# Pooled channel attention block followed by a top-two mixture-of-experts feed-forward layer

A Trainium2 kernel in raw Bass, and a series of changes to it. Each change is traced through the code, then its result is given.

The kernel runs a layer norm, a pooled convolutional channel attention, a second layer norm, and a four-expert feed-forward layer that keeps two experts per token. The feed-forward part walks 2304 tokens in six chunks of 384; each chunk has six passes, in which the tensor engine forms two hidden tiles, the scalar engine applies GELU, the vector engine (with the scalar engine on some passes) splits the result into a high and a low part, and the second product follows two passes later. PSUM banks are reused along the way: `x2` tiles lie in banks 2 to 7, the transposed normalised chunks in banks 0 and 3 to 7, then hidden tiles in 0 to 3, expert outputs in 4 and 5, and gate values in 6 and 7. Idle matmuls of a zeroed tile fill gaps on the tensor queue. Every engine has its own instruction stream, and semaphores with explicit counts order the streams against each other.

## The inputs

The reference program's inputs, by name, type and shape:

~~~text
x: float32 [1, 96, 48, 48]
L0_conv_w_qkv: float32 [288, 96]
L0_conv_b_qkv: float32 [288]
L0_conv_w_dw: float32 [288, 1, 3, 3]
L0_conv_b_dw: float32 [288]
L0_conv_w_proj: float32 [96, 96]
L0_conv_b_proj: float32 [96]
L0_conv_temperature: float32 [8, 1, 1]
L0_conv_a1: float32 [1]
L0_conv_a2: float32 [1]
L0_conv_a3: float32 [1]
L0_conv_a4: float32 [1]
L0_ffn_gate_w: float32 [96, 4]
L0_ffn_gate_b: float32 [4]
L0_ffn_w1: float32 [4, 96, 384]
L0_ffn_b1: float32 [4, 384]
L0_ffn_w2: float32 [4, 384, 96]
L0_ffn_b2: float32 [4, 96]
~~~

## The kernel

This version passes the check below. Parts that the changes do not touch are left out, as marked.

~~~python
import concourse.bass as bass
from concourse import mybir
from contextlib import ExitStack
F32 = mybir.dt.float32
F32R = mybir.dt.float32r
BF16 = mybir.dt.bfloat16
I32 = mybir.dt.int32
ALU = mybir.AluOpType
ACT = mybir.ActivationFunctionType
AX = mybir.AxisListType
C = 96
IMG = 48
TOK = IMG * IMG
POOL = IMG // 2
PIX = POOL * POOL
PAD = POOL + 2
HEADS = 8
DH = C // HEADS
KEEP = (DH // 2, DH * 2 // 3, DH * 3 // 4, DH * 4 // 5)
E = 4
HID = 4 * C
HT = HID // 128
NH = E * HT
CH = 384
NCH = TOK // CH
TPC = CH // 128
NT = TOK // 128
HALF = NCH // 2
NPAIR = NH // 2
LAG = 2
IDLE = (29, 4, 0, 0, 14, 0, 16, 0)
TURNS_IN_FIRST = ((1, 2), (3,), (4, 5), (), (), ())
IDLE_CHUNKS = ((0, 0, 0, 0, 0, 0), (0, 0, 0, 0, 0, 0))
IDLE_TURN = ((0, 3, 3, 0, 0, 0), (0, 2, 2, 0, 0, 0))
SECOND_CHUNK = {3: ((0, 0), (0, 1), (0, 2)), 4: ((0, 3), (1, 0), (1, 1))}
HIGH_BY_SCALAR = ((1,), (0, 2), (1, 3, 5))
TURN_GATES_AT = 2
LN_GROUPS = ((0, 3, 6), (0, 1, 3, 6))
BY_SCALAR = (1, 4)
QKV_BANKS = (0, 1, 2, 3, 6, 7)
TURN_AT = 4
HB = 3
BANK = 512
TB = PIX // C
HP = PIX // 2
P_QKV = 0
P_PROJ = P_QKV + 3 * C
P_GATE = P_PROJ + C
P_DW = P_GATE + E
P_SPLIT = P_DW + 27
P_BDW = P_SPLIT
P_BPROJ = P_BDW + 3
P_TEMP = P_BPROJ + 1
P_A = P_TEMP + 1
P_B2 = P_A + 4
P_END = P_B2 + E
K_ID = 0
K_BLK = K_ID + 128
K_TRI = K_BLK + C
K_TRIE = K_TRI + DH * DH
K_END = K_TRIE + E * E
QKV_ORDER = [(g, c) for half in range(2) for g in (2, 1, 0) for c in range(half * HALF, (half + 1) * HALF)]
def finished(q):
    return tuple(e for e in range(E) if (HT * e + HT - 1) // 2 == q)
def gated_now(c, p):
    if is_chunk(c, 0):
        return ()
    if is_chunk(c, 1):
        return SECOND_CHUNK.get(p, ())
    if p < LAG:
        return tuple((c - 1, e) for e in finished(p - LAG + NPAIR))
    return tuple((c, e) for e in finished(p - LAG))
def high_by_scalar(c, p):
    if is_chunk(c, 0):
        return p in HIGH_BY_SCALAR[0]
    return p in HIGH_BY_SCALAR[1 if is_chunk(c, 1) else 2]
def hi_count(c, p):
    each = [NPAIR - len(done) for done in HIGH_BY_SCALAR]
    now = p + 1 - sum(high_by_scalar(c, q) for q in range(p + 1))
    if is_chunk(c, 0):
        return now
    if is_chunk(c, 1):
        return each[0] + now
    return each[0] + each[1] + (c - 2) * each[2] + now
def is_chunk(c, n):
    return isinstance(c, int) and c == n
def build(nc, x, xt, par, b1, w1, w2, const, sel, out):
    ctx = ExitStack()
    with ctx:
        def sb(name, shape, dt=F32):
            return ctx.enter_context(nc.sbuf_tensor(name, shape, dt))
        def sem(name):
            return ctx.enter_context(nc.semaphore(name))
        psum = ctx.enter_context(nc.psum_tensor("psum", [128, 8 * BANK], F32))
        def bank(b, rows=C, cols=BANK, at=0):
            return psum[0:rows, b * BANK + at:b * BANK + at + cols]
# ... lines 97 to 189 left out
        dve_chain = sem("dve_chain")
        ln = [{n: sem(f"ln{i}_{n}") for n in
               ("stats", "rstd", "by_vector", "by_scalar", "turned", "hi", "lo")} for i in range(2)]
        x2T_done = sem("x2T_done")
        gate_split = sem("gate_split")
        qkv_done, pool_done = sem("qkv_done"), sem("pool_done")
        kconv_done, k_ready = sem("kconv_done"), sem("k_ready")
# ... lines 197 to 216 left out
        def padded(g):
            return pooled[:, g * PAD * PAD:(g + 1) * PAD * PAD].rearrange("p (a b) -> p a b", b=PAD)
        def tap(g, t, r0=0, rows=POOL):
            dy, dx = divmod(t, 3)
            return padded(g)[:, r0 + dy:r0 + dy + rows, dx:dx + POOL]
        def by_tile(t):
            return t[:, :].rearrange("p (t e) -> p t e", e=E)
        def per_expert(t):
            return t[:, :].unsqueeze(2).broadcast_to([128, NT, E])
        def grid(ap):
            return ap.rearrange("p (a b) -> p a b", b=POOL)
        def turn_bank(i, c):
            if i == 0:
                return 4 + c % 2
            return 2 + c if c else 0
        def v_buffer(t):
            ap, at = (vprod, t - 7) if t >= 7 else (xnT, t - 4) if t >= 4 else (xT, t - 1)
            return ap[0:C, at * PIX:(at + 1) * PIX]
        def tap_of(t, ap, b):
            dy, dx = divmod(t, 3)
            r = b * POOL // 2 + dy
            return ap[:, :].rearrange("p (a b) -> p a b", b=PAD)[:, r:r + POOL // 2, dx:dx + POOL]
        def x2_views(b, y):
            xv = xs[:, b * TOK // 2:(b + 1) * TOK // 2].rearrange("p (a y b x) -> p y a b x", y=2, b=POOL, x=2)
            return xv[:, y], grid(pr[:, b * HP:(b + 1) * HP]).unsqueeze(3).broadcast_to([C, POOL // 2, POOL, 2])
        def cols(ap, c, n=CH):
            return ap[:, bass.ds(c * n, n)]
        @block.sync
        def _(sp):
# ... lines 246 to 251 left out
            sp.dma_start(w2s[:, :].rearrange("p (j d) -> p j d", d=C),
                         w2.rearrange("e (t p) d -> p (e t) d", p=128)).then_inc(w2_in, 16)
            with sp.Fori(0, NCH) as c:
                sp.wait_ge(acc_done, c * E + E)
                sp.dma_start(out[:, bass.ds(c * CH, CH)], cols(xs, c)).then_inc(out_done, 16)
            sp.wait_ge(out_done, 16 * NCH)
        @block.gpsimd
        def _(pool):
            def low(dst, src, hi, done):
                return pool.tensor_tensor(dst, src, hi.bitcast(F32), ALU.subtract).then_inc(done, 1)
            def split_gates():
                pool.wait_ge(ginv_done, 1)
                pool.tensor_tensor(by_tile(gate), by_tile(gate), per_expert(ginv), ALU.mult).then_inc(gchain, 1)
                part = gparts[:, :].rearrange("p (t k e) -> p t k e", k=3, e=E)
                pool.wait_ge(gchain, 1)
                pool.tensor_copy(part[:, :, 0], by_tile(gate)).then_inc(gchain, 1)
                pool.wait_ge(gchain, 2)
                pool.tensor_tensor(by_tile(gs), by_tile(gate), part[:, :, 0], ALU.subtract).then_inc(gchain, 1)
                pool.wait_ge(gchain, 3)
                pool.tensor_copy(part[:, :, 1], by_tile(gs)).then_inc(gchain, 1)
                pool.wait_ge(gchain, 4)
                pool.tensor_tensor(part[:, :, 2], by_tile(gs), part[:, :, 1], ALU.subtract).then_inc(gparts_done, 1)
# ... lines 274 to 283 left out
            def low_diagonal(t):
                w = P_DW + 9 + t
                pool.tensor_scalar(diag_lo[:, t * C:(t + 1) * C], ident[0:C, 0:C],
                                   par_lo[0:C, w:w + 1].bitcast(F32), None, ALU.mult).then_inc(diag_set, 1)
            for t in range(5):
                low_diagonal(t)
            for c in range(NCH):
                pool.wait_ge(ln[0]["hi"], c + 1)
                low(cols(xn_lo, c)[0:C], cols(xn, c), cols(xn_hi, c)[0:C], ln[0]["lo"])
            for t in range(5, 9):
                low_diagonal(t)
# ... lines 295 to 305 left out
            pool.wait_ge(w_split, 4)
            pool.wait_ge(gate_split, 1)
            low(gate_r[:, E:2 * E], pars[:, P_GATE:P_GATE + E], gate_r[:, 0:E], gate_split)
            pool.wait_ge(gate_split, 2)
            pool.wait_ge(x_in, 16)
            pool.wait_ge(proj_ready, 2)
# ... lines 312 to 321 left out
            pool.wait_ge(sel_set, 2)
            for c in range(NCH):
                pool.wait_ge(ln[1]["hi"], c + 1)
                low(cols(xn_lo, c)[0:C], cols(xn, c), cols(xn_hi, c)[0:C], ln[1]["lo"])
            pool.wait_ge(ln[1]["lo"], NCH)
            split_gates()
            for c in range(NCH):
                for e in range(E):
                    pool.wait_ge(y_gated, c * E + e + 1)
# ... lines 331 to 334 left out
        def _(act):
# ... lines 336 to 343 left out
            act.activation(par_hi[:, :], pars[:, 0:P_SPLIT], ACT.Copy).then_inc(par_split, 1)
            act.activation(gate_r[:, 0:E], pars[:, P_GATE:P_GATE + E], ACT.Copy).then_inc(gate_split, 1)
            for t in range(9):
                w = P_DW + 9 + t
                act.activation(diag_hi[:, t * C:(t + 1) * C], ident[0:C, 0:C], ACT.Copy,
                               scale=pars[0:C, w:w + 1]).then_inc(diag_set, 1)
            def normalise(i, c, src):
                act.wait_ge(ln[i]["rstd"], sum(c >= d for d in LN_GROUPS[i]))
                for k in range(c * TPC, (c + 1) * TPC):
                    act.activation(xnT[:, k * C:(k + 1) * C], src(k), ACT.Identity, scale=seed[:, k:k + 1],
                                   bias=nmr[:, k:k + 1]).then_inc(ln[i]["by_scalar"], 1)
            def take(i, c):
                act.wait_ge(ln[i]["turned"], c + 1)
                act.activation(cols(xn_hi, c)[0:C], bank(turn_bank(i, c), cols=CH), ACT.Copy)
                act.activation(cols(xn, c), bank(turn_bank(i, c), cols=CH), ACT.Copy).then_inc(ln[i]["hi"], 1)
            for half in range(2):
                normalise(0, BY_SCALAR[half], lambda k: xT[:, k * C:(k + 1) * C])
# ... lines 361 to 366 left out
            def v_product(t):
                w = pars[0:C, P_DW + 18 + t:P_DW + 19 + t]
                if t == 0:
                    act.activation(grid(vc[:, :]), tap(2, t), ACT.Identity, scale=w,
                                   bias=pars[0:C, P_BDW + 2:P_BDW + 3]).then_inc(vprod_done, 1)
                else:
                    act.activation(grid(v_buffer(t)), tap(2, t), ACT.Copy, scale=w).then_inc(vprod_done, 1)
            act.wait_ge(pool_done, 12)
# ... lines 375 to 403 left out
            def gelu(c, p):
                act.wait_ge(l1_done, c * NPAIR + p + 1)
                if not (is_chunk(c, 0) and p < 2):
                    act.wait_ge(h_split, c * NPAIR + p - 1)
                src = psum[:, (p % 2) * 2 * BANK:(p % 2 + 1) * 2 * BANK].rearrange(
                    "p (j n) -> p j n", n=BANK)[:, :, 0:CH]
                if high_by_scalar(c, p):
                    if not (is_chunk(c, 0) and p < HB):
                        act.wait_ge(l2_done, 2 * (c * NPAIR + p - HB + 1))
                    act.activation(cols(h_hi, p % HB, 2 * CH).rearrange("p (j n) -> p j n", n=CH), src, ACT.Gelu)
                act.activation(cols(hf, p % 2, 2 * CH).rearrange("p (j n) -> p j n", n=CH), src,
                               ACT.Gelu).then_inc(gelu_done, 1)
            def gates(c, e):
                act.wait_ge(gb_done, c * E + e + 1)
                if not is_chunk(c, 0):
                    act.wait_ge(y_gated, (c - 1) * E + e + 1)
                act.activation(cols(gb, e), bank(6 + e % 2, cols=CH), ACT.Copy).then_inc(gb_copied, 1)
            def take_gates(b):
                act.wait_ge(gT_done, b + 1)
                act.activation(gateT[0:3 * E, b * 768:(b + 1) * 768],
                               psum[0:3 * E, (6 + b % 2) * BANK:(6 + b % 2) * BANK + 384].bitcast(BF16),
                               ACT.Copy).then_inc(gT_copied, 1)
            def keep_outputs(q):
                for e in finished(q):
                    act.wait_ge(l2_done, (e + 1) * HT)
                    act.activation(cols(y0, e), bank(4 + e % 2, cols=CH), ACT.Identity,
                                   bias=pars[0:C, P_B2 + e:P_B2 + e + 1]).then_inc(y0_done, 1)
            def chunk(c):
                for p in range(NPAIR):
                    gelu(c, p)
                    if is_chunk(c, 0):
                        if p == 1:
                            normalise(1, BY_SCALAR[1], x2_tile)
                        for d in TURNS_IN_FIRST[p]:
                            take(1, d)
                        if p == 4:
                            act.wait_ge(gscore_done, NCH)
                            act.activation(g8[:, :], bank(7, 128, NT * 2 * E), ACT.Copy).then_inc(gscore_copied, 1)
                        if p >= LAG:
                            keep_outputs(p - LAG)
                        if p == 4:
                            act.wait_ge(gsub_done, 1)
                            act.activation(ge[:, :], gs[:, :], ACT.Exp).then_inc(gexp_done, 1)
                    if is_chunk(c, 1):
                        if p < LAG:
                            keep_outputs(p - LAG + NPAIR)
                        if p == TURN_GATES_AT:
                            act.wait_ge(ones_set, 2)
                            take_gates(0)
                            take_gates(1)
                        if p == TURN_GATES_AT + 1:
                            take_gates(2)
                    for d, e in gated_now(c, p):
                        gates(d, e)
            chunk(0)
            chunk(1)
            with act.Fori(2, NCH) as c:
                chunk(c)
            for q in range(NPAIR - LAG, NPAIR):
                for e in finished(q):
                    gates(NCH - 1, e)
        @block.vector
        def _(dve):
            chain = [0]
            def link(ins, meanwhile=None):
                chain[0] += 1
                ins.then_inc(dve_chain, 1)
                if meanwhile:
                    meanwhile()
                dve.wait_ge(dve_chain, chain[0])
            def rsqrt(y, v, nh, t, u, meanwhile=None):
                dve.tensor_scalar(nh, v, -0.5, None, ALU.mult)
                link(dve.tensor_scalar(y.bitcast(I32), v.bitcast(I32), -0.5, 1597463007.0, ALU.mult, ALU.add),
                     meanwhile)
                link(dve.tensor_tensor(t, y, y, ALU.mult), meanwhile)
                link(dve.tensor_tensor(t, t, nh, ALU.mult), meanwhile)
                dve.scalar_tensor_tensor(y, t, 1.5, y, ALU.add, ALU.mult)
                link(dve.scalar_tensor_tensor(u, t, 1.5, t, ALU.add, ALU.mult), meanwhile)
                link(dve.scalar_tensor_tensor(t, t, 1.5, u, ALU.add, ALU.mult), meanwhile)
                link(dve.scalar_tensor_tensor(y, t, 1.5, y, ALU.add, ALU.mult), meanwhile)
                link(dve.tensor_tensor(t, y, y, ALU.mult), meanwhile)
                link(dve.tensor_tensor(t, t, nh, ALU.mult), meanwhile)
                return dve.scalar_tensor_tensor(y, t, 1.5, y, ALU.add, ALU.mult)
            def ln_vector(i, eps, src, ready):
                done = ln[i]["stats"]
                moments = mv[:, :].rearrange("p (t k) -> p t k", k=2)
                groups = [range(c * TPC, d * TPC) for c, d in zip(LN_GROUPS[i], LN_GROUPS[i][1:])]
                def statistics(k):
                    ready(k)
                    dve.bn_stats(stats[:, k * 6:(k + 1) * 6], src(k)).then_inc(done, 1)
                def normalise(k):
                    dve.tensor_scalar(xnT[:, k * C:(k + 1) * C], src(k), mv[:, 2 * k:2 * k + 1],
                                      seed[:, k:k + 1], ALU.subtract, ALU.mult).then_inc(ln[i]["by_vector"], 1)
                def by_vector(tiles):
                    return [(normalise, k) for k in tiles if k // TPC not in BY_SCALAR]
                for k in groups[0]:
                    statistics(k)
                for n, tiles in enumerate(groups):
                    z = slice(tiles[0], tiles[-1] + 1)
                    for k in tiles:
                        dve.wait_ge(done, k + 1)
                        ins = dve.bn_aggr(mv[:, 2 * k:2 * k + 2], stats[:, k * 6:(k + 1) * 6])
                    others = iter((by_vector(groups[n - 1]) if n else []) +
                                  ([(statistics, k) for k in groups[n + 1]] if n + 1 < len(groups) else []))
                    def meanwhile():
                        for work, k in others:
                            work(k)
                            break
                    link(ins, meanwhile)
                    link(dve.tensor_scalar(var[:, z], moments[:, z, 1], eps, None, ALU.add))
                    link(rsqrt(seed[:, z], var[:, z], nhalf[:, z], newton[:, z], newton2[:, z], meanwhile))
                    dve.scalar_tensor_tensor(nmr[:, z], moments[:, z, 0], -1.0, seed[:, z], ALU.mult,
                                             ALU.mult).then_inc(ln[i]["rstd"], 1)
                    for work, k in others:
                        work(k)
                for work, k in by_vector(groups[-1]):
                    work(k)
            def x_arrives(k):
                if k % (NT // 2) == 0:
                    dve.wait_ge(xt_in[k // (NT // 2)], 16)
            dve.memset(idle_b[:, :].bitcast(F32), 0.0).then_inc(idle_set, 1)
            ln_vector(0, 1e-6, lambda k: xT[:, k * C:(k + 1) * C], x_arrives)
            dve.wait_ge(ones_set, 1)
            for n, (g, c) in enumerate(QKV_ORDER):
                dve.wait_ge(qkv_done, n + 1)
                src = bank(QKV_BANKS[n % 6], cols=CH).rearrange("p (a y b x) -> p a b y x", y=2, b=POOL, x=2)
                dve.tensor_reduce(padded(g)[:, 1 + 4 * c:5 + 4 * c, 1:1 + POOL], src, AX.XY,
                                  ALU.max).then_inc(pool_done, 1)
            dve.wait_ge(pool_done, 18)
            for t in range(9):
                w = pars[0:C, P_DW + t:P_DW + t + 1]
                for b in range(2):
                    o = grid(qkc[:, b * HP:(b + 1) * HP])
                    i = tap(0, t, b * POOL // 2, POOL // 2)
                    if t == 0:
                        ins = dve.tensor_scalar(o, i, w, pars[0:C, P_BDW:P_BDW + 1], ALU.mult, ALU.add)
                    else:
                        dve.wait_ge(qtap_done, 2 * (t - 1) + b + 1)
                        ins = dve.scalar_tensor_tensor(o, i, w, o, ALU.mult, ALU.add)
                    ins.then_inc(qtap_done if t < 8 else qconv_done, 1)
            dve.wait_ge(qconv_done, 2)
            dve.wait_ge(ssq_done, 1)
            q = qkc[:, 0:PIX]
            link(dve.scalar_tensor_tensor(sqj[:, :], q, 1.0, q, ALU.mult, ALU.mult, accum_out=ssq[:, 0:1]))
            link(dve.tensor_scalar(n2[:, :], ssq[:, :], 1e-24, None, ALU.max))
            rsqrt(rnorm[:, :], n2[:, :], n2h[:, :], n2t[:, :], n2u[:, :]).then_inc(rnorm_done, 1)
            dve.wait_ge(rnorm_done, 1)
            link(dve.tensor_tensor(rqt[:, :], rnorm[:, 0:1], pars[0:C, P_TEMP:P_TEMP + 1], ALU.mult))
            dve.wait_ge(score_done, 1)
            link(dve.scalar_tensor_tensor(sq_blk[:, :], bank(0, cols=C), rqt[:, 0:1], cst[0:C, K_BLK:K_BLK + C],
                                          ALU.mult, ALU.mult))
            dve.wait_ge(rk_spread, 1)
            link(dve.tensor_tensor(sc_blk[:, :], sq_blk[:, :], bank(1, cols=C), ALU.mult))
            link(dve.tensor_reduce(sc[:, :], sc_blk[:, :].rearrange("p (h d) -> p d h", d=DH), AX.X, ALU.add))
            dve.tensor_reduce(nmax[:, :], sc[:, :], AX.X, ALU.max, negate=True).then_inc(nmax_done, 1)
            other = sc[:, :].unsqueeze(1).broadcast_to([C, DH, DH])
            own = sc[:, :].unsqueeze(2).broadcast_to([C, DH, DH])
# ... lines 561 to 588 left out
            def x2_arrives(k):
                if k % TPC == 0:
                    dve.wait_ge(x2T_done, k // TPC + 1)
            ln_vector(1, 1e-5, lambda k: bank(2 + k // TPC, 128, C, at=k % TPC * C), x2_arrives)
            def scores_less_maximum():
                dve.wait_ge(gscore_copied, 1)
                g8v = g8[:, :].rearrange("p (t k e) -> p t k e", k=2, e=E)
                link(dve.tensor_tensor(by_tile(gs), g8v[:, :, 0], g8v[:, :, 1], ALU.add))
                link(dve.tensor_reduce(gm[:, :], by_tile(gs), AX.X, ALU.max))
                dve.tensor_tensor(by_tile(gs), by_tile(gs), per_expert(gm), ALU.subtract).then_inc(gsub_done, 1)
            def compare_experts():
                dve.wait_ge(gexp_done, 1)
                link(dve.tensor_reduce(gm[:, :], by_tile(ge), AX.X, ALU.add))
                link(dve.reciprocal(gm[:, :], gm[:, :]))
                link(dve.tensor_tensor(by_tile(gs), by_tile(ge), per_expert(gm), ALU.mult))
                g4 = gcmp[:, :].rearrange("p (t i j) -> p t i j", i=E, j=E)
                other = by_tile(gs).unsqueeze(2).broadcast_to([128, NT, E, E])
                own = by_tile(gs).unsqueeze(3).broadcast_to([128, NT, E, E])
                link(dve.tensor_tensor(g4, other, own, ALU.is_gt))
                for i in range(1, E):
                    dve.tensor_tensor(g4[:, :, i, 0:i], other[:, :, i, 0:i], own[:, :, i, 0:i],
                                      ALU.is_ge).then_inc(gcompared, 1)
            def sum_chosen():
                dve.wait_ge(gcompared, E - 1)
                g4 = gcmp[:, :].rearrange("p (t i j) -> p t i j", i=E, j=E)
                link(dve.tensor_reduce(grank[:, :], g4, AX.X, ALU.add))
                link(dve.scalar_tensor_tensor(gate[:, :], grank[:, :], 2.0, gs[:, :], ALU.is_lt, ALU.mult))
                link(dve.tensor_reduce(gm[:, :], by_tile(gate), AX.X, ALU.add))
                link(dve.tensor_scalar(gm[:, :], gm[:, :], 1e-9, None, ALU.add))
                dve.reciprocal(ginv[:, :], gm[:, :]).then_inc(ginv_done, 1)
            def output(c, e):
                dve.wait_ge(gb_copied, c * E + e + 1)
                if not is_chunk(c, 0):
                    dve.wait_ge(acc_done, (c - 1) * E + e + 1)
                if is_chunk(c, 0):
                    dve.wait_ge(y0_done, e + 1)
                    dve.tensor_tensor(cols(yg, e), cols(y0, e), cols(gb, e), ALU.mult).then_inc(y_gated, 1)
                else:
                    dve.wait_ge(l2_done, c * NH + (e + 1) * HT)
                    dve.scalar_tensor_tensor(cols(yg, e), bank(4 + e % 2, cols=CH),
                                             pars[0:C, P_B2 + e:P_B2 + e + 1], cols(gb, e),
                                             ALU.add, ALU.mult).then_inc(y_gated, 1)
            def chunk(c):
                for p in range(NPAIR):
                    n = c * NPAIR + p
                    if is_chunk(c, 0) and p == 4:
                        scores_less_maximum()
                    if is_chunk(c, 0) and p == 5:
                        compare_experts()
                    dve.wait_ge(gelu_done, n + 1)
                    if not (is_chunk(c, 0) and p < HB):
                        dve.wait_ge(l2_done, 2 * (n - HB + 1))
                    h = cols(hf, p % 2, 2 * CH)
                    hi, lo = cols(h_hi, p % HB, 2 * CH), cols(h_lo, p % HB, 2 * CH)
                    if not high_by_scalar(c, p):
                        dve.tensor_copy(hi, h).then_inc(hi_copied, 1)
                        dve.wait_ge(hi_copied, hi_count(c, p))
                    dve.tensor_tensor(lo, h, hi.bitcast(F32), ALU.subtract).then_inc(h_split, 1)
                    if is_chunk(c, 0) and p == 5:
                        sum_chosen()
                    for d, e in gated_now(c, p):
                        output(d, e)
            chunk(0)
            chunk(1)
            with dve.Fori(2, NCH) as c:
                chunk(c)
            for q in range(NPAIR - LAG, NPAIR):
                for e in finished(q):
                    output(NCH - 1, e)
        @block.tensor
        def _(pe):
            def idle(n, b):
                for _ in range(n):
                    pe.matmul(bank(b, 128), idle_b[:, 0:128], idle_b[:, :], start=True, stop=True)
            def turn_back(i, c):
                if i == 0 and c >= 2:
                    pe.wait_ge(ln[i]["hi"], c - 1)
                which = "by_scalar" if c in BY_SCALAR else "by_vector"
                before = sum((d in BY_SCALAR) == (c in BY_SCALAR) for d in range(c)) * TPC
                if i == 1 and c:
                    pe.wait_ge(ln[i][which], before + TPC)
                idle(IDLE_TURN[i][c], turn_bank(i, c))
                for t in range(TPC):
                    k = c * TPC + t
                    pe.wait_ge(ln[i][which], before + t + 1)
                    ins = pe.transpose(bank(turn_bank(i, c), cols=128, at=t * 128), xnT[:, k * C:(k + 1) * C], ident)
                ins.then_inc(ln[i]["turned"], 1)
            def three(o, w_hi, w_lo, m_hi, m_lo, start=True, stop=True):
                pe.matmul(o, w_hi, m_hi, start=start, stop=False)
                pe.matmul(o, w_lo, m_hi, start=False, stop=False)
                return pe.matmul(o, w_hi, m_lo, start=False, stop=stop)
            pe.wait_ge(idle_set, 1)
            idle(IDLE[0], 3)
            pe.wait_ge(cst_in, 16)
            for n, (g, c) in enumerate(QKV_ORDER):
                if n == 0:
                    for d in range(HALF):
                        turn_back(0, d)
                    pe.wait_ge(par_split, 2)
                    pe.wait_ge(lastrow_set, 2)
                if n == TURN_AT:
                    for d in range(HALF, NCH):
                        turn_back(0, d)
                if g == 2:
                    pe.wait_ge(ln[0]["lo"], c + 1)
                if n >= 6:
                    pe.wait_ge(pool_done, n - 5)
# ... lines 696 to 712 left out
            def turn(g, b):
                for t in range(TB // 2):
                    at = g * PIX + b * HP + t * C
                    ins = pe.transpose(bank(4 + 2 * g + b, cols=C, at=t * C), qkc[:, at:at + C], ident[0:C, 0:C])
                ins.then_inc(qkT_done, 1)
            pe.wait_ge(pool_done, 18)
            for b in range(2):
                pe.wait_ge(k_ready, b + 1)
                turn(1, b)
            idle(IDLE[2], 1)
            for b in range(2):
                pe.wait_ge(qconv_done, b + 1)
                turn(0, b)
            idle(IDLE[3], 1)
            pe.wait_ge(qkT_copied, 4)
            for j in range(TB):
                ins = pe.matmul(bank(0, cols=C), qkT[:, j * C:(j + 1) * C], qkT[:, PIX + j * C:PIX + (j + 1) * C],
                                start=(j == 0), stop=(j == TB - 1))
            ins.then_inc(score_done, 1)
            idle(IDLE[7], 5)
            pe.wait_ge(rnorm_done, 1)
            pe.matmul(bank(1, cols=C), rnorm[:, 1:2].broadcast_to([C, C]), ident[0:C, 0:C],
                      start=True, stop=True).then_inc(rk_spread, 1)
            idle(IDLE[4], 5)
            pe.wait_ge(att_ready, 1)
            pe.transpose(bank(4, cols=C), att_blk[:, :], ident[0:C, 0:C]).then_inc(attT_done, 1)
            pe.wait_ge(attT_copied, 1)
            pe.wait_ge(v_ready, 8)
            for b in range(2):
                pe.matmul(bank(6 + b, cols=HP), attT[:, :], vc[:, b * HP:(b + 1) * HP],
                          start=True, stop=True).then_inc(av_done, 1)
            for b in range(2):
                pe.wait_ge(gelu_o, b + 1)
                pe.matmul(bank(b, cols=HP), pars[0:C, P_PROJ:P_PROJ + C], go[:, b * HP:(b + 1) * HP],
                          start=True, stop=True).then_inc(proj_done, 1)
            idle(IDLE[5], 2)
            for c in range(NCH):
                pe.wait_ge(x2_ready[c // HALF], 2)
                for t in range(TPC):
                    k = c * TPC + t
                    ins = pe.transpose(bank(2 + c, 128, C, at=t * C), xs[:, k * 128:(k + 1) * 128], ident[0:C, 0:C])
                ins.then_inc(x2T_done, 1)
            idle(IDLE[6], 0)
            turn_back(1, 0)
            def gate_scores(d):
                pe.wait_ge(ln[1]["lo"], d + 1)
                for k in range(d * TPC, (d + 1) * TPC):
                    w = slice(k * 128, (k + 1) * 128)
                    pe.matmul(bank(7, 128, 2 * E, at=k * 2 * E), xn_hi[:, w], gate_r[:, :], start=True, stop=False,
                              skip_group_check=True)
                    ins = pe.matmul(bank(7, 128, E, at=k * 2 * E), xn_lo[:, w], gate_r[:, 0:E], start=False,
                                    stop=True, skip_group_check=True)
                ins.then_inc(gscore_done, 1)
            def turn_gates(b):
                if b == 0:
                    pe.wait_ge(gparts_done, 1)
                    pe.wait_ge(sel_set, 2)
                if b == 2:
                    pe.wait_ge(gT_copied, 1)
                dst = psum[0:3 * E, (6 + b % 2) * BANK:(6 + b % 2) * BANK + 384].bitcast(BF16)
                for t in range(6):
                    k = b * 6 + t
                    ins = pe.transpose(dst[:, t * 128:(t + 1) * 128],
                                       gparts[:, k * 3 * E:(k + 1) * 3 * E], ident_b[:, :])
                ins.then_inc(gT_done, 1)
            pe.wait_ge(ln[1]["hi"], 1)
            pe.wait_ge(ln[1]["lo"], 1)
            pe.wait_ge(w_split, 4)
            def first_product(c, p):
                for j in (2 * p, 2 * p + 1):
                    w = slice(j * 128, (j + 1) * 128)
                    ins = three(bank(2 * (p % 2) + j % 2, 128, CH), w1_hi[:, w], w1_lo[:, w], cols(xn_hi, c),
                                cols(xn_lo, c))
                ins.then_inc(l1_done, 1)
            def spread(c, e):
                if not (is_chunk(c, 0) and e < 2):
                    pe.wait_ge(gb_copied, c * E + e - 1)
                elif e == 0:
                    pe.wait_ge(gT_copied, 3)
                pe.matmul(bank(6 + e % 2, cols=CH), sel_b[:, e * C:(e + 1) * C], cols(gateT, c),
                          start=True, stop=True).then_inc(gb_done, 1)
            def output_bank_free(c, e):
                if is_chunk(c, 0):
                    if e >= 2:
                        pe.wait_ge(y0_done, e - 1)
                elif is_chunk(c, 1) and e < 2:
                    pe.wait_ge(y0_done, E + e - 1)
                else:
                    pe.wait_ge(y_gated, c * E + e - 1)
            def second_product(c, q):
                pe.wait_ge(h_split, c * NPAIR + q + 1)
                for j in (2 * q, 2 * q + 1):
                    e, t = divmod(j, HT)
                    if t == 0:
                        output_bank_free(c, e)
                    o = bank(4 + e % 2, cols=CH)
                    w = slice(j * C, (j + 1) * C)
                    at = (q % HB) * 2 * CH + (j % 2) * CH
                    ins = three(o, w2_hi[:, w], w2_lo[:, w], h_hi[:, at:at + CH], h_lo[:, at:at + CH],
                                start=(t == 0), stop=(t == HT - 1))
                    ins.then_inc(l2_done, 1)
            def chunk(c):
                for p in range(NPAIR):
                    if is_chunk(c, 0) or is_chunk(c, 1):
                        idle(IDLE_CHUNKS[c][p], 6)
                    if not (is_chunk(c, 0) and p < 2):
                        pe.wait_ge(gelu_done, c * NPAIR + p - 1)
                    if is_chunk(c, 0) and p == 1:
                        pe.wait_ge(ln[1]["hi"], 2)
                    first_product(c, p)
                    if is_chunk(c, 0):
                        for d in TURNS_IN_FIRST[p]:
                            turn_back(1, d)
                        if p == LAG:
                            pe.wait_ge(ln[1]["hi"], 3)
                        if p == LAG + 1:
                            pe.wait_ge(ln[1]["hi"], 4)
                            gate_scores(2)
                        if p == LAG + 2:
                            gate_scores(4)
                            gate_scores(5)
                    if is_chunk(c, 1) and p == TURN_GATES_AT + 1:
                        turn_gates(2)
                    if p >= LAG:
                        second_product(c, p - LAG)
                    elif not is_chunk(c, 0):
                        second_product(c - 1, p - LAG + NPAIR)
                    if is_chunk(c, 0) and p == LAG:
                        pe.wait_ge(ln[1]["hi"], NCH)
                        pe.wait_ge(gate_split, 2)
                        gate_scores(0)
                        gate_scores(1)
                    if is_chunk(c, 0) and p == LAG + 1:
                        gate_scores(3)
                    if is_chunk(c, 1) and p == TURN_GATES_AT:
                        turn_gates(0)
                        turn_gates(1)
                    for d, e in gated_now(c, p):
                        spread(d, e)
            chunk(0)
            chunk(1)
            with pe.Fori(2, NCH) as c:
                chunk(c)
            for q in range(NPAIR - LAG, NPAIR):
                second_product(NCH - 1, q)
                for e in finished(q):
                    spread(NCH - 1, e)
def _constants():
    import numpy as np
    k = np.zeros((128, K_END), np.float32)
    k[:, K_ID:K_ID + 128] = np.eye(128)
    k[:C, K_BLK:K_BLK + C] = np.kron(np.eye(HEADS), np.ones((DH, DH)))
    k[:, K_TRI:K_TRI + DH * DH] = np.tril(np.ones((DH, DH)), -1).reshape(-1)
    k[:, K_TRIE:K_TRIE + E * E] = np.tril(np.ones((E, E)), -1).reshape(-1)
    return k
def kernel(x, L0_conv_w_qkv, L0_conv_b_qkv, L0_conv_w_dw, L0_conv_b_dw, L0_conv_w_proj, L0_conv_b_proj,
           L0_conv_temperature, L0_conv_a1, L0_conv_a2, L0_conv_a3, L0_conv_a4,
           L0_ffn_gate_w, L0_ffn_gate_b, L0_ffn_w1, L0_ffn_b1, L0_ffn_w2, L0_ffn_b2):
    import numpy as np
    import concourse.bacc as bacc
    from concourse import mybir as mb
    from concourse.bass_utils import run_bass_kernel_spmd as run
    f = lambda a: np.ascontiguousarray(np.asarray(a))
    par = np.zeros((C + 1, P_END), np.float32)
    par[:C, P_QKV:P_QKV + 3 * C] = f(L0_conv_w_qkv).T
    par[C, P_QKV:P_QKV + 3 * C] = f(L0_conv_b_qkv)
    par[:C, P_PROJ:P_PROJ + C] = f(L0_conv_w_proj).T
    par[:C, P_GATE:P_GATE + E] = f(L0_ffn_gate_w)
    par[C, P_GATE:P_GATE + E] = f(L0_ffn_gate_b)
    par[:C, P_DW:P_DW + 27] = f(L0_conv_w_dw).reshape(3, C, 9).transpose(1, 0, 2).reshape(C, 27)
    par[:C, P_BDW:P_BDW + 3] = f(L0_conv_b_dw).reshape(3, C).T
    par[:C, P_BPROJ] = f(L0_conv_b_proj)
    par[:C, P_TEMP] = np.repeat(f(L0_conv_temperature).reshape(-1), DH)
    for i, a in enumerate((L0_conv_a1, L0_conv_a2, L0_conv_a3, L0_conv_a4)):
        par[:C, P_A + i] = f(a)[0]
    par[:C, P_B2:P_B2 + E] = f(L0_ffn_b2).T
    arrays = {
# ... lines 890 to 896 left out
        "sel": np.tile(np.repeat(np.eye(E, dtype=np.float32), C, axis=1), (3, 1)),
    }
    nc = bacc.Bacc("TRN2", target_bir_lowering=False, num_devices=1)
    args = [nc.dram_tensor(n, a.shape, mb.dt.float32, kind="ExternalInput").ap() for n, a in arrays.items()]
    out = nc.dram_tensor("out", (C, TOK), mb.dt.float32, kind="ExternalOutput").ap()
# ... lines 902 to 905 left out
~~~

## The check

Each version is built for the chip and then run in the instruction-level simulator with its race detector on. The run must end, and the outputs must be finite and agree with the reference within bounds. A version can fail by a data race (a PSUM bank conflict among them), a semaphore race, a deadlock, NaN or inf, wrong values, a read of memory that it has not written, or a refusal by the build. The simulator fills memory that was never written with NaN and refuses most reads of bytes that still belong to an earlier tile.

## Change 1, to the kernel above

~~~diff
--- before.py
+++ after.py
@@ -486,6 +486,7 @@
                 return dve.scalar_tensor_tensor(y, t, 1.5, y, ALU.add, ALU.mult)
             def ln_vector(i, eps, src, ready):
                 done = ln[i]["stats"]
+                urgent = i
                 moments = mv[:, :].rearrange("p (t k) -> p t k", k=2)
                 groups = [range(c * TPC, d * TPC) for c, d in zip(LN_GROUPS[i], LN_GROUPS[i][1:])]
                 def statistics(k):
@@ -503,7 +504,7 @@
                     for k in tiles:
                         dve.wait_ge(done, k + 1)
                         ins = dve.bn_aggr(mv[:, 2 * k:2 * k + 2], stats[:, k * 6:(k + 1) * 6])
-                    others = iter((by_vector(groups[n - 1]) if n else []) +
+                    others = iter((by_vector(groups[n - 1]) if n > urgent else []) +
                                   ([(statistics, k) for k in groups[n + 1]] if n + 1 < len(groups) else []))
                     def meanwhile():
                         for work, k in others:
@@ -514,6 +515,8 @@
                     link(rsqrt(seed[:, z], var[:, z], nhalf[:, z], newton[:, z], newton2[:, z], meanwhile))
                     dve.scalar_tensor_tensor(nmr[:, z], moments[:, z, 0], -1.0, seed[:, z], ALU.mult,
                                              ALU.mult).then_inc(ln[i]["rstd"], 1)
+                    for work, k in (by_vector(tiles) if n < urgent else []):
+                        work(k)
                     for work, k in others:
                         work(k)
                 for work, k in by_vector(groups[-1]):
@@ -775,6 +778,7 @@
                     ins = pe.transpose(dst[:, t * 128:(t + 1) * 128],
                                        gparts[:, k * 3 * E:(k + 1) * 3 * E], ident_b[:, :])
                 ins.then_inc(gT_done, 1)
+            idle(IDLE[1], 1)
             pe.wait_ge(ln[1]["hi"], 1)
             pe.wait_ge(ln[1]["lo"], 1)
             pe.wait_ge(w_split, 4)
~~~

In the second layer norm, the change normalises the first group's vector tiles right after `rstd` rather than during the next group, and it adds `idle(IDLE[1], 1)` before the first product. Two things are to be checked: whether `by_vector` tiles are each normalised exactly once, in the order `turn_back` counts, and whether every reader of bank 1 has finished before the added `idle` writes it.

`LN_GROUPS[1]` is `(0, 1, 3, 6)`, so the second norm's groups are tiles 0–2, 3–8 and 9–17, with `urgent` 1. At `n == 0`, `n < urgent` normalises tiles 0–2, after the linked `rsqrt` that wrote `seed`. At `n == 1` both tests fail. At `n == 2`, `n > urgent` takes tiles 6–8, since chunk 1 is in `BY_SCALAR`; the closing loop takes 9–11 and 15–17. That is twelve increments in chunk order 0, 2, 3, 5, where `before` is 0, 3, 6, 9. In the first norm `urgent` is 0, so `n > urgent` equals `n` and the new loop is empty. Each tile is normalised once, in the counted order.

Bank 1 last held the projection of half 1, from `bank(b, cols=HP)`. `x2_views(b, y)` joins half `b` of `xs` with half `b` of `pr`, and the transposes of chunks 3–5 wait for `x2_ready[1]` to reach 2. That half of `x2` needs the bank's value, so its read precedes the semaphore. The added `idle` stands behind those waits. `first_product` then rewrites bank 1 on the same queue before `l1_done` releases `gelu`.

Verdict: it passes the check.

Result: the version passed the check.

## Change 2, on top of change 1

~~~diff
--- before.py
+++ after.py
@@ -28,9 +28,9 @@
 HALF = NCH // 2
 NPAIR = NH // 2
 LAG = 2
-IDLE = (29, 4, 0, 0, 14, 0, 16, 0)
+IDLE = (29, 6, 0, 0, 14, 0, 4, 0)
 TURNS_IN_FIRST = ((1, 2), (3,), (4, 5), (), (), ())
-IDLE_CHUNKS = ((0, 0, 0, 0, 0, 0), (0, 0, 0, 0, 0, 0))
+IDLE_CHUNKS = ((0, 2, 2, 2, 2, 2), (0, 0, 0, 0, 0, 0))
 IDLE_TURN = ((0, 3, 3, 0, 0, 0), (0, 2, 2, 0, 0, 0))
 SECOND_CHUNK = {3: ((0, 0), (0, 1), (0, 2)), 4: ((0, 3), (1, 0), (1, 1))}
 HIGH_BY_SCALAR = ((1,), (0, 2), (1, 3, 5))
@@ -817,12 +817,12 @@
                     ins.then_inc(l2_done, 1)
             def chunk(c):
                 for p in range(NPAIR):
-                    if is_chunk(c, 0) or is_chunk(c, 1):
-                        idle(IDLE_CHUNKS[c][p], 6)
                     if not (is_chunk(c, 0) and p < 2):
                         pe.wait_ge(gelu_done, c * NPAIR + p - 1)
                     if is_chunk(c, 0) and p == 1:
                         pe.wait_ge(ln[1]["hi"], 2)
+                    if is_chunk(c, 0) or is_chunk(c, 1):
+                        idle(IDLE_CHUNKS[c][p], 2 * (p % 2))
                     first_product(c, p)
                     if is_chunk(c, 0):
                         for d in TURNS_IN_FIRST[p]:
~~~

The change alters idle counts and moves the `idle` call in `chunk` to after the waits, aiming it at bank `2 * (p % 2)` instead of bank 6. Two things are to be checked: whether the `gelu_done` wait covers the last read of that bank for `p >= 2`, and whether bank 2 has no pending reader in the first chunk at `p == 1`.

`gelu(c, p)` reads the bank pair starting at `(p % 2) * 2` and raises `gelu_done` on its last activation. In the first chunk, passes 2, 3, 4 and 5 wait for `gelu_done` 1, 2, 3 and 4, each the pass two earlier, which read the same pair. Pass 1 has two activations with the increment on the second; the Trainium skill's page "PSUM — Partial Sum Buffer" calls the ScalarE queue strict FIFO. The idle matmuls now follow that wait, so the last read of bank 0 or 2 is covered.

Bank 2 before `p == 1` holds `x2` tiles 0–2. The vector engine reads them for statistics and in `normalise`, and `turn_back(1, 0)` has already waited for `by_vector` 3, which is raised by exactly those tiles. No reader is left. `first_product` then overwrites columns 0–383 with `start=True`, and `gelu` waits for `l1_done` from that later matmul.

Pass 0 and the second chunk have zero counts. `IDLE[6]` becomes 4 and `IDLE[1]` 6 at unchanged places behind both `x2_ready` waits, and `idle` touches no semaphore.

Verdict: it passes the check.

Result: the version passed the check.

## Change 3, on top of change 2

~~~diff
--- before.py
+++ after.py
@@ -30,8 +30,9 @@
 LAG = 2
 IDLE = (29, 6, 0, 0, 14, 0, 4, 0)
 TURNS_IN_FIRST = ((1, 2), (3,), (4, 5), (), (), ())
-IDLE_CHUNKS = ((0, 2, 2, 2, 2, 2), (0, 0, 0, 0, 0, 0))
-IDLE_TURN = ((0, 3, 3, 0, 0, 0), (0, 2, 2, 0, 0, 0))
+IDLE_CHUNKS = ((0, 0, 0, 0, 0, 0), (0, 0, 0, 0, 0, 0))
+IDLE_SCORES = (3,3,3,1,1,1)
+IDLE_TURN = ((0,3,3,0,0,0),(0,2,2,2,3,6))
 SECOND_CHUNK = {3: ((0, 0), (0, 1), (0, 2)), 4: ((0, 3), (1, 0), (1, 1))}
 HIGH_BY_SCALAR = ((1,), (0, 2), (1, 3, 5))
 TURN_GATES_AT = 2
@@ -504,7 +505,7 @@
                     for k in tiles:
                         dve.wait_ge(done, k + 1)
                         ins = dve.bn_aggr(mv[:, 2 * k:2 * k + 2], stats[:, k * 6:(k + 1) * 6])
-                    others = iter((by_vector(groups[n - 1]) if n > urgent else []) +
+                    others = iter((by_vector(groups[n - 1]) if n else []) +
                                   ([(statistics, k) for k in groups[n + 1]] if n + 1 < len(groups) else []))
                     def meanwhile():
                         for work, k in others:
@@ -766,6 +767,7 @@
                     ins = pe.matmul(bank(7, 128, E, at=k * 2 * E), xn_lo[:, w], gate_r[:, 0:E], start=False,
                                     stop=True, skip_group_check=True)
                 ins.then_inc(gscore_done, 1)
+                idle(IDLE_SCORES[d], 6)
             def turn_gates(b):
                 if b == 0:
                     pe.wait_ge(gparts_done, 1)
~~~

The change zeroes `IDLE_CHUNKS`, raises counts in `IDLE_TURN`, adds idle matmuls into bank 6 after each `gate_scores`, and builds `others` from the previous group whenever `n` is nonzero. Two things are to be checked: whether bank 6 has no pending reader when `gate_scores` idles into it, and whether each vector tile of the second layer norm raises `ln[1]["by_vector"]` exactly once.

`gate_scores(0)` is the first score call, behind `pe.wait_ge(ln[1]["hi"], NCH)`. The six `hi` increments include that of `take(1, 4)`, placed on its second read of bank 6. The `x2` tiles there were gone earlier, because `turn_back(1, 4)` waits for `by_scalar` 6. The added idles into bank 6 find no pending reader.

With `urgent` 1, `by_vector(tiles) if n < urgent` normalises tiles 0–2 at `n == 0`, after the `nmr` instruction. At `n == 1` the restored `if n` puts the same three tiles at the head of `others`. `link(ins, meanwhile)` calls `meanwhile` before its own wait, so tile 0 is written into `xnT` again. The last `dve_chain` wait covered the end of `rsqrt`, which precedes the first write. The `done` waits up to 9 count statistics issued before that point. Nothing orders the two writes of `xnT`: a data race.

The tiles also raise `by_vector` 15 times instead of 12, so `turn_back(1, 2)` could pass its wait for 6 before tiles 6–8 exist. That comes later: the first repeat is only count 4. On a chip the repeated bytes are equal; the miscount is what harms.

Verdict: it fails with a data race.

Result: the version failed with a data race.

~~~text
RaceCondition: Single-core race (core 0)
WRITE(xnT) without proper synchronization with prior op WRITE(xnT) which is DVE instruction #172, but this WRITE is only synchronized with DVE instructions through #170.
Prior Instruction I-825 : DVE TensorScalarPtr out=[dt.float32@xnT_set:[[1728, 128], [1, 96]]] in=[dt.float32@psum_set+1024:[[4096, 128], [1, 96]], dt.float32@mv_set:[[36, 128], [1, 1]], dt.float32@seed_set:[[18, 128], [1, 1]]] op0=AluOpType.subtract reverse0=False op1=AluOpType.mult reverse1=False apply_transpose=False is_tensor_scalar_addr=False is_scalar_tensor_tensor=False is_tensor_tensor_scan=False negate_second_output=False  update:S[ln1_by_vector]++1
[cut]
~~~

## Change 4, on top of change 2

~~~diff
--- before.py
+++ after.py
@@ -30,8 +30,9 @@
 LAG = 2
 IDLE = (29, 6, 0, 0, 14, 0, 4, 0)
 TURNS_IN_FIRST = ((1, 2), (3,), (4, 5), (), (), ())
-IDLE_CHUNKS = ((0, 2, 2, 2, 2, 2), (0, 0, 0, 0, 0, 0))
-IDLE_TURN = ((0, 3, 3, 0, 0, 0), (0, 2, 2, 0, 0, 0))
+IDLE_CHUNKS = ((0, 0, 0, 0, 0, 0), (0, 0, 0, 0, 0, 0))
+IDLE_SCORES = (1,1,1,1,1,0)
+IDLE_TURN = ((0,3,3,0,0,0),(0,2,2,2,0,0))
 SECOND_CHUNK = {3: ((0, 0), (0, 1), (0, 2)), 4: ((0, 3), (1, 0), (1, 1))}
 HIGH_BY_SCALAR = ((1,), (0, 2), (1, 3, 5))
 TURN_GATES_AT = 2
@@ -766,6 +767,7 @@
                     ins = pe.matmul(bank(7, 128, E, at=k * 2 * E), xn_lo[:, w], gate_r[:, 0:E], start=False,
                                     stop=True, skip_group_check=True)
                 ins.then_inc(gscore_done, 1)
+                idle(IDLE_SCORES[d], 6)
             def turn_gates(b):
                 if b == 0:
                     pe.wait_ge(gparts_done, 1)
@@ -825,8 +827,9 @@
                         idle(IDLE_CHUNKS[c][p], 2 * (p % 2))
                     first_product(c, p)
                     if is_chunk(c, 0):
-                        for d in TURNS_IN_FIRST[p]:
-                            turn_back(1, d)
+                        if p < LAG:
+                            for d in TURNS_IN_FIRST[p]:
+                                turn_back(1, d)
                         if p == LAG:
                             pe.wait_ge(ln[1]["hi"], 3)
                         if p == LAG + 1:
~~~

The change zeroes `IDLE_CHUNKS`, retunes `IDLE_TURN`, adds idle matmuls into bank 6 after each `gate_scores`, and limits the `turn_back` loop in the first chunk to `p < LAG`. Two things are to be checked: whether `ln[1]["turned"]` reaches every count that `take` waits for, and whether every reader of bank 6 has finished when the idle matmuls in `gate_scores` write it.

`turn_back` raises `turned` once per call. For the second norm the calls are `turn_back(1, 0)`, then chunks 1 and 2 in pass 0 and chunk 3 in pass 1. `TURNS_IN_FIRST[2]` is `(4, 5)`, but `if p < LAG` with `LAG` 2 shuts pass 2 out, so `turned` ends at 4. The scalar engine's `chunk(0)` still loops over `TURNS_IN_FIRST[p]` without that test: after `gelu(0, 2)` it enters `take(1, 4)` and waits for `turned` 5.

The tensor engine in pass 2 gets past `hi` 3 and `second_product(0, 0)`, then waits for `hi` `NCH`, which is 6. Chunks 0 to 3 have given 4, and the fifth belongs to the stuck `take(1, 4)`. The scalar engine waits for a fifth `turned` that the tensor queue no longer contains, and the tensor engine waits for `hi` counts behind that stop. The low-part loop on the gpsimd engine stops too, at `hi` 5.

`idle(IDLE_SCORES[d], 6)` follows the first `gate_scores`, behind the same wait for six `hi`. That wait would cover the read of bank 6 by `take(1, 4)`, so this place holds, but it is never reached.

Verdict: it deadlocks.

Result: the version deadlocked.

~~~text
DeadlockException: Deadlock detected!
simulate(): machine quiescent with 11 timeline(s) still parked — deadlock:
  The program has branches, so an instruction said to be still to come may never run.
  Core 0: ACT is stuck at I-359 (Activation, kernel.py:358): ln1_turned (Sem129) is 4 and must be >= 5. Everything found on this core that adds to it has run; PE I-1500 (Matmult, kernel.py:678) is the last in program order.
  Core 0: PE is stuck at I-1518 (EventSemaphore, just before kernel.py:765): ln1_hi (Sem130) is 4 and must be >= 6. ACT I-360 (Activation, kernel.py:359) would add 1, but comes 1 instruction after I-359, where ACT is stuck; 1 more instruction would add to it.
[cut]
~~~
